# First version: hand-synchronised three-layer CIN with gathers, split-precision float32r matmuls and a top MLP

A Trainium2 kernel in raw Bass, reviewed for correctness before it was run.

## The reference

~~~python
import numpy as np
import jax
import jax.numpy as jnp
def _softmax(x, axis=-1):
    return jax.nn.softmax(x, axis=axis)
def _gelu(x):
    return jax.nn.gelu(x, approximate=True)
def _silu(x):
    return jax.nn.silu(x)
def _sigmoid(x):
    return jax.nn.sigmoid(x)
def _layernorm(x, axis=-1, eps=1e-05):
    m = jnp.mean(x, axis=axis, keepdims=True)
    v = jnp.var(x, axis=axis, keepdims=True)
    return (x - m) / jnp.sqrt(v + eps)
def _scatter_add(tgt, idx, src, axis=0):
    return tgt.at[idx].add(src)
def _segment_sum(src, seg, n):
    return jax.ops.segment_sum(src, seg, n)
kernel_name = 'mk_dlrm_tower_d1_rec_r8_eb191a'
def setup_inputs(seed: int=0):
    np.random.seed(seed)
    _w = jnp.asarray
    def _rec_inputs():
        import jax
        import jax.numpy as jnp
        _tk = jax.random.key(seed)
        dense_ctx = jax.random.normal(jax.random.fold_in(_tk, 190), (1024, 16), jnp.float32)
        ids = jnp.stack([jax.random.randint(jax.random.fold_in(_tk, 200 + f), (1024,), 0, v, jnp.int32) for f, v in enumerate([12500, 12500, 125000, 12500, 1000, 1250, 1250, 12500, 1250, 12500, 125000, 125000, 12500, 1000, 125000, 125000, 125000, 1000, 125000, 1250, 1250, 12500, 1000, 1000, 1000, 1000, 12500, 125000, 1250, 125000, 1000, 1250, 1000, 12500, 12500, 12500, 1250, 1250, 125000])], axis=1)
        tbl_0 = 0.05 * jax.random.normal(jax.random.fold_in(_tk, 500 + 0), (12500, 16), jnp.float32)
        tbl_1 = 0.05 * jax.random.normal(jax.random.fold_in(_tk, 500 + 1), (12500, 16), jnp.float32)
        tbl_2 = 0.05 * jax.random.normal(jax.random.fold_in(_tk, 500 + 2), (125000, 16), jnp.float32)
        tbl_3 = 0.05 * jax.random.normal(jax.random.fold_in(_tk, 500 + 3), (12500, 16), jnp.float32)
        tbl_4 = 0.05 * jax.random.normal(jax.random.fold_in(_tk, 500 + 4), (1000, 16), jnp.float32)
        tbl_5 = 0.05 * jax.random.normal(jax.random.fold_in(_tk, 500 + 5), (1250, 16), jnp.float32)
        tbl_6 = 0.05 * jax.random.normal(jax.random.fold_in(_tk, 500 + 6), (1250, 16), jnp.float32)
        tbl_7 = 0.05 * jax.random.normal(jax.random.fold_in(_tk, 500 + 7), (12500, 16), jnp.float32)
        tbl_8 = 0.05 * jax.random.normal(jax.random.fold_in(_tk, 500 + 8), (1250, 16), jnp.float32)
        tbl_9 = 0.05 * jax.random.normal(jax.random.fold_in(_tk, 500 + 9), (12500, 16), jnp.float32)
        tbl_10 = 0.05 * jax.random.normal(jax.random.fold_in(_tk, 500 + 10), (125000, 16), jnp.float32)
        tbl_11 = 0.05 * jax.random.normal(jax.random.fold_in(_tk, 500 + 11), (125000, 16), jnp.float32)
        tbl_12 = 0.05 * jax.random.normal(jax.random.fold_in(_tk, 500 + 12), (12500, 16), jnp.float32)
        tbl_13 = 0.05 * jax.random.normal(jax.random.fold_in(_tk, 500 + 13), (1000, 16), jnp.float32)
        tbl_14 = 0.05 * jax.random.normal(jax.random.fold_in(_tk, 500 + 14), (125000, 16), jnp.float32)
        tbl_15 = 0.05 * jax.random.normal(jax.random.fold_in(_tk, 500 + 15), (125000, 16), jnp.float32)
        tbl_16 = 0.05 * jax.random.normal(jax.random.fold_in(_tk, 500 + 16), (125000, 16), jnp.float32)
        tbl_17 = 0.05 * jax.random.normal(jax.random.fold_in(_tk, 500 + 17), (1000, 16), jnp.float32)
        tbl_18 = 0.05 * jax.random.normal(jax.random.fold_in(_tk, 500 + 18), (125000, 16), jnp.float32)
        tbl_19 = 0.05 * jax.random.normal(jax.random.fold_in(_tk, 500 + 19), (1250, 16), jnp.float32)
        tbl_20 = 0.05 * jax.random.normal(jax.random.fold_in(_tk, 500 + 20), (1250, 16), jnp.float32)
        tbl_21 = 0.05 * jax.random.normal(jax.random.fold_in(_tk, 500 + 21), (12500, 16), jnp.float32)
        tbl_22 = 0.05 * jax.random.normal(jax.random.fold_in(_tk, 500 + 22), (1000, 16), jnp.float32)
        tbl_23 = 0.05 * jax.random.normal(jax.random.fold_in(_tk, 500 + 23), (1000, 16), jnp.float32)
        tbl_24 = 0.05 * jax.random.normal(jax.random.fold_in(_tk, 500 + 24), (1000, 16), jnp.float32)
        tbl_25 = 0.05 * jax.random.normal(jax.random.fold_in(_tk, 500 + 25), (1000, 16), jnp.float32)
        tbl_26 = 0.05 * jax.random.normal(jax.random.fold_in(_tk, 500 + 26), (12500, 16), jnp.float32)
        tbl_27 = 0.05 * jax.random.normal(jax.random.fold_in(_tk, 500 + 27), (125000, 16), jnp.float32)
        tbl_28 = 0.05 * jax.random.normal(jax.random.fold_in(_tk, 500 + 28), (1250, 16), jnp.float32)
        tbl_29 = 0.05 * jax.random.normal(jax.random.fold_in(_tk, 500 + 29), (125000, 16), jnp.float32)
        tbl_30 = 0.05 * jax.random.normal(jax.random.fold_in(_tk, 500 + 30), (1000, 16), jnp.float32)
        tbl_31 = 0.05 * jax.random.normal(jax.random.fold_in(_tk, 500 + 31), (1250, 16), jnp.float32)
        tbl_32 = 0.05 * jax.random.normal(jax.random.fold_in(_tk, 500 + 32), (1000, 16), jnp.float32)
        tbl_33 = 0.05 * jax.random.normal(jax.random.fold_in(_tk, 500 + 33), (12500, 16), jnp.float32)
        tbl_34 = 0.05 * jax.random.normal(jax.random.fold_in(_tk, 500 + 34), (12500, 16), jnp.float32)
        tbl_35 = 0.05 * jax.random.normal(jax.random.fold_in(_tk, 500 + 35), (12500, 16), jnp.float32)
        tbl_36 = 0.05 * jax.random.normal(jax.random.fold_in(_tk, 500 + 36), (1250, 16), jnp.float32)
        tbl_37 = 0.05 * jax.random.normal(jax.random.fold_in(_tk, 500 + 37), (1250, 16), jnp.float32)
        tbl_38 = 0.05 * jax.random.normal(jax.random.fold_in(_tk, 500 + 38), (125000, 16), jnp.float32)
        _rk = jax.random.fold_in(_tk, 7)
        W_top1 = 0.05 * jax.random.normal(jax.random.fold_in(_tk, 801), (400, 512), jnp.float32)
        W_top2 = 0.0441942 * jax.random.normal(jax.random.fold_in(_tk, 802), (512, 256), jnp.float32)
        W_top3 = 0.0625 * jax.random.normal(jax.random.fold_in(_tk, 803), (256, 1), jnp.float32)
        b_top1 = jnp.zeros((512,), jnp.float32)
        b_top2 = jnp.zeros((256,), jnp.float32)
        return (dense_ctx, ids, tbl_0, tbl_1, tbl_2, tbl_3, tbl_4, tbl_5, tbl_6, tbl_7, tbl_8, tbl_9, tbl_10, tbl_11, tbl_12, tbl_13, tbl_14, tbl_15, tbl_16, tbl_17, tbl_18, tbl_19, tbl_20, tbl_21, tbl_22, tbl_23, tbl_24, tbl_25, tbl_26, tbl_27, tbl_28, tbl_29, tbl_30, tbl_31, tbl_32, tbl_33, tbl_34, tbl_35, tbl_36, tbl_37, tbl_38, W_top1, b_top1, W_top2, b_top2, W_top3)
    dense_ctx, ids, tbl_0, tbl_1, tbl_2, tbl_3, tbl_4, tbl_5, tbl_6, tbl_7, tbl_8, tbl_9, tbl_10, tbl_11, tbl_12, tbl_13, tbl_14, tbl_15, tbl_16, tbl_17, tbl_18, tbl_19, tbl_20, tbl_21, tbl_22, tbl_23, tbl_24, tbl_25, tbl_26, tbl_27, tbl_28, tbl_29, tbl_30, tbl_31, tbl_32, tbl_33, tbl_34, tbl_35, tbl_36, tbl_37, tbl_38, W_top1, b_top1, W_top2, b_top2, W_top3 = _rec_inputs()
    def _L0_rec_setup():
        import jax, jax.numpy as jnp
        import numpy as np
        B, F0, D = (256, 39, 16)
        CROSS = [128, 128, 128]
        key = jax.random.key(seed)
        k0, k1, k2, k3 = jax.random.split(key, 4)
        inputs = jax.random.normal(k0, (B, F0, D), dtype=jnp.float32)
        f0 = jax.random.normal(k1, (F0 * F0, CROSS[0]), dtype=jnp.float32) * 0.05
        f1 = jax.random.normal(k2, (CROSS[0] * F0, CROSS[1]), dtype=jnp.float32) * 0.05
        f2 = jax.random.normal(k3, (CROSS[1] * F0, CROSS[2]), dtype=jnp.float32) * 0.05
        return {'inputs': inputs, 'f0': f0, 'f1': f1, 'f2': f2}
    _L0_rec_all = _L0_rec_setup()
    _L0_rec_in = {k: v for k, v in _L0_rec_all.items() if k in ('f0', 'f1', 'f2')}
    del _L0_rec_all
    return {'dense_ctx': dense_ctx, 'ids': ids, 'tbl_0': tbl_0, 'tbl_1': tbl_1, 'tbl_2': tbl_2, 'tbl_3': tbl_3, 'tbl_4': tbl_4, 'tbl_5': tbl_5, 'tbl_6': tbl_6, 'tbl_7': tbl_7, 'tbl_8': tbl_8, 'tbl_9': tbl_9, 'tbl_10': tbl_10, 'tbl_11': tbl_11, 'tbl_12': tbl_12, 'tbl_13': tbl_13, 'tbl_14': tbl_14, 'tbl_15': tbl_15, 'tbl_16': tbl_16, 'tbl_17': tbl_17, 'tbl_18': tbl_18, 'tbl_19': tbl_19, 'tbl_20': tbl_20, 'tbl_21': tbl_21, 'tbl_22': tbl_22, 'tbl_23': tbl_23, 'tbl_24': tbl_24, 'tbl_25': tbl_25, 'tbl_26': tbl_26, 'tbl_27': tbl_27, 'tbl_28': tbl_28, 'tbl_29': tbl_29, 'tbl_30': tbl_30, 'tbl_31': tbl_31, 'tbl_32': tbl_32, 'tbl_33': tbl_33, 'tbl_34': tbl_34, 'tbl_35': tbl_35, 'tbl_36': tbl_36, 'tbl_37': tbl_37, 'tbl_38': tbl_38, 'W_top1': W_top1, 'b_top1': b_top1, 'W_top2': W_top2, 'b_top2': b_top2, 'W_top3': W_top3, 'L0_rec_f0': _L0_rec_in['f0'], 'L0_rec_f1': _L0_rec_in['f1'], 'L0_rec_f2': _L0_rec_in['f2']}
def reference(dense_ctx, ids, tbl_0, tbl_1, tbl_2, tbl_3, tbl_4, tbl_5, tbl_6, tbl_7, tbl_8, tbl_9, tbl_10, tbl_11, tbl_12, tbl_13, tbl_14, tbl_15, tbl_16, tbl_17, tbl_18, tbl_19, tbl_20, tbl_21, tbl_22, tbl_23, tbl_24, tbl_25, tbl_26, tbl_27, tbl_28, tbl_29, tbl_30, tbl_31, tbl_32, tbl_33, tbl_34, tbl_35, tbl_36, tbl_37, tbl_38, W_top1, b_top1, W_top2, b_top2, W_top3, L0_rec_f0, L0_rec_f1, L0_rec_f2):
    import jax
    import jax.numpy as jnp
    def _L0_rec_ref(inputs, f0, f1, f2):
        import jax, jax.numpy as jnp
        import numpy as np
        B, F0, D = (256, 39, 16)
        CROSS = [128, 128, 128]
        filters = [f0, f1, f2]
        x0 = inputs
        xk = inputs
        outs = []
        for W in filters:
            b, f, d = x0.shape
            g = xk.shape[1]
            z = jnp.einsum('bfd,bgd->bfgd', x0, xk).reshape(b, f * g, d)
            cur = jnp.einsum('bpd,pm->bmd', z, W)
            outs.append(cur)
            xk = cur
        result = jnp.concatenate(outs, axis=1)
        return jnp.sum(result, axis=-1)
    e = jnp.stack([tbl_0[ids[:, 0]], tbl_1[ids[:, 1]], tbl_2[ids[:, 2]], tbl_3[ids[:, 3]], tbl_4[ids[:, 4]], tbl_5[ids[:, 5]], tbl_6[ids[:, 6]], tbl_7[ids[:, 7]], tbl_8[ids[:, 8]], tbl_9[ids[:, 9]], tbl_10[ids[:, 10]], tbl_11[ids[:, 11]], tbl_12[ids[:, 12]], tbl_13[ids[:, 13]], tbl_14[ids[:, 14]], tbl_15[ids[:, 15]], tbl_16[ids[:, 16]], tbl_17[ids[:, 17]], tbl_18[ids[:, 18]], tbl_19[ids[:, 19]], tbl_20[ids[:, 20]], tbl_21[ids[:, 21]], tbl_22[ids[:, 22]], tbl_23[ids[:, 23]], tbl_24[ids[:, 24]], tbl_25[ids[:, 25]], tbl_26[ids[:, 26]], tbl_27[ids[:, 27]], tbl_28[ids[:, 28]], tbl_29[ids[:, 29]], tbl_30[ids[:, 30]], tbl_31[ids[:, 31]], tbl_32[ids[:, 32]], tbl_33[ids[:, 33]], tbl_34[ids[:, 34]], tbl_35[ids[:, 35]], tbl_36[ids[:, 36]], tbl_37[ids[:, 37]], tbl_38[ids[:, 38]]], axis=1)
    z = _L0_rec_ref(e, L0_rec_f0, L0_rec_f1, L0_rec_f2)
    z = z.reshape(z.shape[0], -1)
    h = jnp.concatenate([z, dense_ctx], axis=1)
    h = jnp.maximum(h @ W_top1 + b_top1, 0.0)
    h = jnp.maximum(h @ W_top2 + b_top2, 0.0)
    y = h @ W_top3
    return y
_drawn_inputs = setup_inputs
def setup_inputs(seed=0):
    import zlib
    import numpy as np
    out = dict(_drawn_inputs(seed))
    spreads = {'b_top1': (0.0, 0.566), 'b_top2': (0.0, 0.1)}
    factors = {'tbl_0': 4.454,
     'tbl_1': 4.719,
     'tbl_2': 4.728,
     'tbl_3': 5.007,
     'tbl_4': 4.876,
     'tbl_5': 4.884,
     'tbl_6': 4.847,
     'tbl_7': 4.815,
     'tbl_8': 4.935,
     'tbl_9': 4.569,
     'tbl_10': 5.1,
     'tbl_11': 4.552,
     'tbl_12': 4.261,
     'tbl_13': 4.464,
     'tbl_14': 4.4,
     'tbl_15': 4.824,
     'tbl_16': 5.047,
     'tbl_17': 4.797,
     'tbl_18': 5.097,
     'tbl_19': 4.865,
     'tbl_20': 4.922,
     'tbl_21': 4.914,
     'tbl_22': 4.447,
     'tbl_23': 4.604,
     'tbl_24': 4.557,
     'tbl_25': 4.516,
     'tbl_26': 4.786,
     'tbl_27': 5.022,
     'tbl_28': 4.66,
     'tbl_29': 4.95,
     'tbl_30': 4.858,
     'tbl_31': 4.302,
     'tbl_32': 4.796,
     'tbl_33': 4.766,
     'tbl_34': 4.292,
     'tbl_35': 4.626,
     'tbl_36': 4.879,
     'tbl_37': 4.841,
     'tbl_38': 4.907,
     'L0_rec_f1': 5.15,
     'L0_rec_f2': 8.0}
    for name, (base, spread) in spreads.items():
        noise = np.random.default_rng([zlib.crc32(name.encode()), seed]).standard_normal(out[name].shape)
        drawn = base * np.exp(spread * noise) if base else spread * noise
        out[name] = jnp.asarray(drawn.astype(out[name].dtype))
    for name, factor in factors.items():
        out[name] = (out[name] * factor).astype(out[name].dtype)
    return out
~~~

## The kernel

A first version; none has passed the check yet.

The kernel computes the whole recommendation tower on one core: 39 embedding gathers, three CIN layers and a three-layer MLP, for eight quads of 128 samples. Layer 1 uses the symmetry of the pairs through cyclic shifts. Layer 2 splits its operands into float32r high and low parts and shares the weighted sum between ScalarE, VectorE and GpSimd. Layer 3 is folded into per-sample sums. All five engines run their own loop, and the next tile's layer 1 and the previous quad's top layers are interleaved with layer 2 under explicit semaphores.

~~~python
import concourse.bass as bass
from concourse import mybir
from contextlib import ExitStack
FP32 = mybir.dt.float32
F32R = mybir.dt.float32r
I32 = mybir.dt.int32
ALU = mybir.AluOpType
ACT = mybir.ActivationFunctionType
AX = mybir.AxisListType
B, F, D, H = 1024, 39, 16, 128
N1, N2, ND = 512, 256, 16
P = 128
BLK_B = P // D
TILE_B = 4 * BLK_B
QUADS = B // P
TILES, BLOCKS = 4, 16
COLS = 4 * P
REP = 3
ONE = REP * F
HI = ONE + 1
LO = HI + F
ROW = LO + F
FX = F + 1
SHIFTS = [*range(1, F // 2 + 1), 0]
PAIRK = (len(SHIFTS) + REP - 1) // REP
LAST_ROWS = (len(SHIFTS) - REP * (PAIRK - 1)) * F
PIECES = 10
A_PIECES = [1, 3, 6, 8]
D_PIECES = [q for q in range(PIECES) if q not in A_PIECES]
D_OPS = sum(min(4, F - 4 * q) for q in D_PIECES)
A_F = 4 * len(A_PIECES)
ACC = 4
PARTS = A_F + ACC
TREE = 5
D_BANKS, A_BANKS = 3, 2
S_TA, S_TS = 1, 3
S_SEL = [6 + 4 * k for k in range(PAIRK)]
S_PAIR = [9 + 4 * k for k in range(PAIRK)]
S_L3, S_H1, S_H2, S_Y = 20, 24, 27, 30
def g_slots(tile):
    return {8: -2, 18: -1, (33 if tile == 0 else 28): 0, 38: 1}
GATHER_PER_BLOCK = 4
def cin_kernel(nc, t, tables, out):
    ctx = ExitStack()
    with ctx:
        def sb(name, shape, dt=FP32):
            return ctx.enter_context(nc.sbuf_tensor(name, shape, dt))
        def bank(name):
            return ctx.enter_context(nc.psum_tensor(name, [P, 512], FP32))
        def sem(name):
            return ctx.enter_context(nc.semaphore(name))
        ident = sb("ident", [P, P])
        blockmask = sb("blockmask", [P, BLK_B])
        sel_raw = sb("sel_raw", [2 * F, PAIRK * REP * F])
        sel = sb("sel", [2 * F, PAIRK, REP * F], F32R)
        w0 = sb("w0", [REP * F, PAIRK, H])
        w0_swapped = sb("w0_swapped", [REP * F, PAIRK, H])
        w1 = sb("w1", [P, F, H])
        w1_hi = sb("w1_hi", [P, F * H], F32R)
        w1_lo = sb("w1_lo", [P, F * H], F32R)
        w2 = sb("w2", [P, F, H])
        wt1 = sb("wt1", [P, 3, N1])
        wt1_dense = sb("wt1_dense", [ND, N1])
        wt2 = sb("wt2", [P, N1 // P, N2])
        wt3 = sb("wt3", [P, N2 // P])
        bt1 = sb("bt1", [P, N1 // P])
        bt2 = sb("bt2", [P, N2 // P])
        dense = sb("dense", [ND, B])
        ids = sb("ids", [P, QUADS, F], I32)
        emb = sb("emb", [P, F, D])
        emb_rows = sb("emb_rows", [P, D, ROW])
        x_cols = [sb(f"x_cols{i}", [P, 4, ROW]) for i in range(TILES)]
        x_rep = sb("x_rep", [REP * F, COLS])
        x_parts = sb("x_parts", [2 * F, COLS], F32R)
        pairs = [sb(f"pairs{i}", [REP * F, COLS]) for i in range(2)]
        cur1_hi = [sb(f"cur1_hi{i}", [P, COLS], F32R) for i in range(2)]
        cur1_lo = [sb(f"cur1_lo{i}", [P, COLS], F32R) for i in range(2)]
        parts = [sb(f"parts{i}", [P, PARTS, H]) for i in range(2)]
        cur2 = [sb(f"cur2_{i}", [P, H]) for i in range(2)]
        x_diag = [sb(f"x_diag{i}", [P, FX, BLK_B]) for i in range(2)]
        G = sb("G", [P, TILES, FX, TILE_B])
        sum1 = sb("sum1", [P, B])
        sum3 = sb("sum3", [P, P])
        h1 = sb("h1", [P, N1 // P, P])
        h2 = sb("h2", [P, N2 // P, P])
        y = sb("y", [1, B])
        l2d = [bank(f"l2d{i}") for i in range(D_BANKS)]
        l2a = [bank(f"l2a{i}") for i in range(A_BANKS)]
        xbank = bank("xbank")
        cur1_bank = bank("cur1_bank")
        gbank = bank("gbank")
        x_rows = t["x_rows"]
        const_loaded = sem("const_loaded")
        w0_loaded = sem("w0_loaded")
        w1_loaded = sem("w1_loaded")
        top_loaded = sem("top_loaded")
        ids_loaded = sem("ids_loaded")
        sel_ready = sem("sel_ready")
        w0_ready = sem("w0_ready")
        w1_hi_ready = sem("w1_hi_ready")
        w1_lo_ready = sem("w1_lo_ready")
        gathered = sem("gathered")
        rows_copied = sem("rows_copied")
        rows_low = sem("rows_low")
        rows_stored = sem("rows_stored")
        ones_set = sem("ones_set")
        x_loaded = [sem(f"x_loaded{i}") for i in range(TILES)]
        transposed = sem("transposed")
        x_rep_ready = sem("x_rep_ready")
        x_parts_ready = sem("x_parts_ready")
        selected = sem("selected")
        pairs_ready = sem("pairs_ready")
        pairs_used = sem("pairs_used")
        cur1_hi_ready = sem("cur1_hi_ready")
        cur1_lo_ready = sem("cur1_lo_ready")
        sum1_ready = sem("sum1_ready")
        l2d_ready = sem("l2d_ready")
        l2a_ready = sem("l2a_ready")
        acc_done = sem("acc_done")
        prod_done = sem("prod_done")
        tree_done = sem("tree_done")
        x_diag_ready = sem("x_diag_ready")
        g_ready = sem("g_ready")
        g_copied = sem("g_copied")
        l3_ready = sem("l3_ready")
        l3_copied = sem("l3_copied")
        h1_ready = sem("h1_ready")
        h1_copied = sem("h1_copied")
        h2_ready = sem("h2_ready")
        h2_copied = sem("h2_copied")
        y_ready = sem("y_ready")
        y_copied = sem("y_copied")
        out_stored = sem("out_stored")
        block = ctx.enter_context(nc.Block())
        def wait(eng, s, value):
            if not isinstance(value, int) or value > 0:
                eng.wait_ge(s, value)
        def value(eng, v):
            if not isinstance(v, int):
                eng.compute_val(v)
            return v
        def over_quads(eng, quad):
            quad(0, True, False)
            with eng.Fori(1, QUADS - 1) as u:
                quad(u, False, False)
            quad(QUADS - 1, False, True)
        @block.sync
        def _(sp):
            sp.dma_start(ids[:], t["ids"].rearrange("(u p) f -> p u f", p=P)).then_inc(ids_loaded, 16)
            sp.dma_start(w1[:], t["w1"].rearrange("(f g) m -> g f m", g=H)).then_inc(w1_loaded, 16)
            sp.dma_start(ident[:], t["ident"]).then_inc(const_loaded, 16)
            sp.dma_start(blockmask[:], t["blockmask"]).then_inc(const_loaded, 16)
            sp.dma_start(sel_raw[:], t["sel"]).then_inc(const_loaded, 16)
            whole = REP * F * (PAIRK - 1)
            for dst, src, rows in ((w0, t["w0"], LAST_ROWS), (w0_swapped, t["w0_swapped"], LAST_ROWS - F)):
                sp.dma_start(dst[:, 0:PAIRK - 1, :],
                             src[0:whole, :].rearrange("(k p) m -> p k m", p=REP * F)).then_inc(w0_loaded, 16)
                sp.dma_start(dst[0:rows, PAIRK - 1, :], src[whole:whole + rows, :]).then_inc(w0_loaded, 16)
            def store_rows(u):
                row, copied = value(sp, u * (P * D)), value(sp, u + 1)
                sp.wait_ge(rows_copied, copied)
                sp.wait_ge(rows_low, copied)
                sp.dma_start(x_rows[bass.ds(row, P * D), :].rearrange("(b d) r -> b (d r)", d=D),
                             emb_rows[:].rearrange("p d r -> p (d r)")).then_inc(rows_stored, 16)
            def load_tile(u, i):
                row = value(sp, u * (P * D) + i * COLS)
                diag_used = value(sp, (u - 1) * BLOCKS + 4 * (i + 1))
                weighed = value(sp, ((u - 1) * BLOCKS + 4 * (i + 1)) * len(A_PIECES))
                stored = value(sp, (u + 1) * 16)
                wait(sp, x_diag_ready, diag_used)
                wait(sp, prod_done, weighed)
                wait(sp, rows_stored, stored)
                sp.dma_start(x_cols[i][:], x_rows[bass.ds(row, COLS), :].rearrange("(j c) r -> c j r", c=P)
                             ).then_inc(x_loaded[i], 16)
            store_rows(0)
            load_tile(0, 0)
            load_tile(0, 1)
            sp.dma_start(w2[:], t["w2"].rearrange("(f g) m -> g f m", g=H)).then_inc(top_loaded, 16)
            sp.dma_start(wt1[:], t["wt1"][0:3 * P, :].rearrange("(k p) n -> p k n", p=P)).then_inc(top_loaded, 16)
            sp.dma_start(wt1_dense[:], t["wt1"][3 * P:3 * P + ND, :]).then_inc(top_loaded, 16)
            sp.dma_start(wt2[:], t["wt2"].rearrange("(k p) n -> p k n", p=P)).then_inc(top_loaded, 16)
            sp.dma_start(wt3[:], t["wt3"]).then_inc(top_loaded, 16)
            sp.dma_start(bt1[:], t["bt1"]).then_inc(top_loaded, 16)
            sp.dma_start(bt2[:], t["bt2"]).then_inc(top_loaded, 16)
            sp.dma_start(dense[:], t["dense"]).then_inc(top_loaded, 16)
            def quad(u, first, last):
                load_tile(u, 2)
                load_tile(u, 3)
                if not last:
                    store_rows(u + 1)
                    load_tile(u + 1, 0)
                    load_tile(u + 1, 1)
            over_quads(sp, quad)
            sp.wait_ge(y_copied, QUADS)
            sp.dma_start(out, y[:]).then_inc(out_stored, 16)
            sp.wait_ge(out_stored, 16)
        @block.gpsimd
        def _(pool):
            def gather(u, f):
                pool.indirect_dma_start(
                    emb[:, f, :], None, tables[f],
                    bass.IndirectOffsetOnAxis(ap=next_ids[:, f:f + 1], axis=0)).then_inc(gathered, 16)
            def add_parts(u, n):
                g, v, c = u * BLOCKS + n, parts[n % 2], cur2[n % 2]
                pool.wait_ge(prod_done, (g + 1) * len(A_PIECES))
                pool.wait_ge(acc_done, (g + 1) * D_OPS)
                wait(pool, g_ready, g - 1)
                steps = [(v[:, 0:10], v[:, 0:10], v[:, 10:20]), (v[:, 0:5], v[:, 0:5], v[:, 5:10]),
                         (v[:, 0:2], v[:, 0:2], v[:, 2:4]), (v[:, 0], v[:, 0], v[:, 1]), (c[:], v[:, 0], v[:, 4])]
                for i, (o, a, b) in enumerate(steps):
                    if i:
                        pool.wait_ge(tree_done, g * TREE + i)
                    pool.tensor_tensor(o, a, b, ALU.add).then_inc(tree_done, 1)
            next_ids = sb("next_ids", [P, F], I32)
            ids_moved = sem("ids_moved")
            def move_ids(u):
                pool.tensor_copy(next_ids[:], ids[:, u, :]).then_inc(ids_moved, 1)
                pool.wait_ge(ids_moved, u + 1)
            pool.memset(emb_rows[:, :, ONE:ONE + 1], 1.0).then_inc(ones_set, 1)
            pool.wait_ge(ids_loaded, 16)
            move_ids(0)
            for f in range(F):
                gather(0, f)
            def quad(u, first, last):
                for n in range(BLOCKS):
                    if not last:
                        if n == 0:
                            pool.wait_ge(gathered, (u + 1) * F * 16)
                            pool.wait_ge(rows_copied, u + 1)
                            pool.wait_ge(rows_low, u + 1)
                            move_ids(u + 1)
                    add_parts(u, n)
                    if not last:
                        for f in range(GATHER_PER_BLOCK * n, min(F, GATHER_PER_BLOCK * (n + 1))):
                            gather(u + 1, f)
            over_quads(pool, quad)
        @block.scalar
        def _(act):
            def copy_rows(u):
                act.wait_ge(gathered, (u + 1) * F * 16)
                wait(act, rows_stored, u * 16)
                src = emb[:].rearrange("p f d -> p d f")
                for r in range(REP):
                    nc.scalar.activation(emb_rows[:, :, r * F:(r + 1) * F], src, ACT.Copy)
                nc.scalar.activation(emb_rows[:, :, HI:LO].bitcast(F32R), src, ACT.Copy).then_inc(rows_copied, 1)
            def weigh_piece(u, n, q):
                g, i = u * BLOCKS + n, A_PIECES.index(q)
                k = g * len(A_PIECES) + i
                if i == 0:
                    wait(act, tree_done, (g - 1) * TREE)
                    act.wait_ge(x_loaded[n // 4], (u + 1) * 16)
                act.wait_ge(l2a_ready, k + 1)
                src = l2a[(n * len(A_PIECES) + i) % A_BANKS]
                for r in range(4):
                    f = 4 * q + r
                    last = nc.scalar.activation(parts[n % 2][:, 4 * i + r, :], src[:, r * H:(r + 1) * H], ACT.Copy,
                                                scale=x_cols[n // 4][:, n % 4, f:f + 1])
                last.then_inc(prod_done, 1)
            def copy_x_rep(tile):
                act.wait_ge(transposed, 2 * tile + 1)
                wait(act, pairs_ready, tile * PAIRK)
                nc.scalar.activation(x_rep[:], xbank[0:REP * F, :], ACT.Copy).then_inc(x_rep_ready, 1)
            def copy_x_parts(tile):
                act.wait_ge(transposed, 2 * tile + 2)
                wait(act, selected, tile * PAIRK)
                nc.scalar.activation(x_parts[:], xbank[0:2 * F, :], ACT.Copy).then_inc(x_parts_ready, 1)
            def copy_cur1_hi(tile, i):
                act.wait_ge(pairs_used, (tile + 1) * PAIRK)
                wait(act, l2d_ready, (tile - 1) * 4 * len(D_PIECES))
                nc.scalar.activation(cur1_hi[i % 2][:], cur1_bank[:], ACT.Copy).then_inc(cur1_hi_ready, 1)
            def copy_g(u, n):
                g = u * BLOCKS + n
                act.wait_ge(g_ready, g + 1)
                if n == 0:
                    wait(act, h1_ready, u)
                dst = G[:, n // 4, :, (n % 4) * BLK_B:(n % 4 + 1) * BLK_B]
                nc.scalar.activation(dst, gbank[:, 0:FX * BLK_B].rearrange("p (f b) -> p f b", b=BLK_B),
                                     ACT.Copy).then_inc(g_copied, 1)
            def copy_l3(u):
                act.wait_ge(l3_ready, u + 1)
                wait(act, h1_ready, u)
                nc.scalar.activation(sum3[:], gbank[:, 0:P], ACT.Copy).then_inc(l3_copied, 1)
            def relu(u, ready, used, dst, bias, done):
                act.wait_ge(ready, u + 1)
                wait(act, used, u)
                for m in range(dst.shape[1]):
                    last = nc.scalar.activation(dst[:, m, :], gbank[:, m * P:(m + 1) * P], ACT.Relu,
                                                bias=bias[:, m:m + 1])
                last.then_inc(done, 1)
            def relu1(u):
                relu(u, h1_ready, h2_ready, h1, bt1, h1_copied)
            def relu2(u):
                relu(u, h2_ready, y_ready, h2, bt2, h2_copied)
            def copy_y(u):
                act.wait_ge(y_ready, u + 1)
                nc.scalar.activation(y[:, bass.ds(u * P, P)], gbank[0:1, 0:P], ACT.Copy).then_inc(y_copied, 1)
            act.wait_ge(w1_loaded, 16)
            nc.scalar.activation(w1_hi[:], w1[:].rearrange("p f m -> p (f m)"), ACT.Copy).then_inc(w1_hi_ready, 1)
            act.wait_ge(ones_set, 1)
            copy_rows(0)
            copy_x_rep(0)
            copy_x_parts(0)
            copy_cur1_hi(0, 0)
            act.wait_ge(top_loaded, 8 * 16)
            def quad(u, first, last):
                for i in range(TILES):
                    tile, more = u * TILES + i, not (last and i == TILES - 1)
                    gs = g_slots(i)
                    for s in range(4 * PIECES):
                        n, q = 4 * i + s // PIECES, s % PIECES
                        if q in A_PIECES:
                            weigh_piece(u, n, q)
                        if more and s == S_TA:
                            copy_x_rep(tile + 1)
                        if more and s == S_TS:
                            copy_x_parts(tile + 1)
                        if s in gs:
                            b = 4 * i + gs[s]
                            if b >= 0:
                                copy_g(u, b)
                            elif not first:
                                copy_g(u - 1, BLOCKS + b)
                        if i == 0 and not first:
                            if s == S_L3 + 1:
                                copy_l3(u - 1)
                            if s == S_H1 + 1:
                                relu1(u - 1)
                            if s == S_H2 + 1:
                                relu2(u - 1)
                            if s == S_Y + 1:
                                copy_y(u - 1)
                        if i == 2 and s == 34 and not last:
                            copy_rows(u + 1)
                        if more and s == S_PAIR[-1] + 1:
                            copy_cur1_hi(tile + 1, i + 1)
            over_quads(act, quad)
            u = QUADS - 1
            copy_g(u, BLOCKS - 2)
            copy_g(u, BLOCKS - 1)
            copy_l3(u)
            relu1(u)
            relu2(u)
            copy_y(u)
        @block.vector
        def _(dve):
            def low_rows(u):
                dve.wait_ge(rows_copied, u + 1)
                nc.vector.tensor_tensor(emb_rows[:, :, LO:ROW], emb[:].rearrange("p f d -> p d f"),
                                        emb_rows[:, :, HI:LO], ALU.subtract).then_inc(rows_low, 1)
            def sum_piece(u, n, q):
                g, i = u * BLOCKS + n, D_PIECES.index(q)
                if i == 0:
                    wait(dve, tree_done, (g - 1) * TREE)
                    dve.wait_ge(x_loaded[n // 4], (u + 1) * 16)
                dve.wait_ge(l2d_ready, g * len(D_PIECES) + i + 1)
                src = l2d[(n * len(D_PIECES) + i) % D_BANKS]
                for r in range(min(4, F - 4 * q)):
                    f, e = 4 * q + r, 4 * i + r
                    acc = parts[n % 2][:, A_F + r, :]
                    x = x_cols[n // 4][:, n % 4, f:f + 1]
                    if i == 0:
                        nc.vector.tensor_scalar(acc, src[:, r * H:(r + 1) * H], x, None, ALU.mult
                                                ).then_inc(acc_done, 1)
                    else:
                        if r % 2 == 0:
                            dve.wait_ge(acc_done, g * D_OPS + min(e + 2 - ACC, D_OPS))
                        nc.vector.scalar_tensor_tensor(acc, src[:, r * H:(r + 1) * H], x, acc, ALU.mult, ALU.add
                                                       ).then_inc(acc_done, 1)
            def make_pairs(tile, k):
                rows = REP * F if k < PAIRK - 1 else LAST_ROWS
                g = tile * PAIRK + k
                if k == 0:
                    dve.wait_ge(x_rep_ready, tile + 1)
                dve.wait_ge(selected, g + 1)
                wait(dve, pairs_used, g - 1)
                nc.vector.tensor_tensor(pairs[k % 2][0:rows, :], xbank[0:rows, :], x_rep[0:rows, :], ALU.mult
                                        ).then_inc(pairs_ready, 1)
            def take_cur1(tile, col, i):
                dve.wait_ge(cur1_hi_ready, tile + 1)
                nc.vector.tensor_tensor(cur1_lo[i % 2][:], cur1_bank[:], cur1_hi[i % 2][:].bitcast(FP32),
                                        ALU.subtract).then_inc(cur1_lo_ready, 1)
                nc.vector.tensor_reduce(sum1[:, bass.ds(col, TILE_B)],
                                        cur1_bank[:].rearrange("p (b d) -> p b d", d=D), AX.X, ALU.add
                                        ).then_inc(sum1_ready, 1)
            def make_x_diag(u, n):
                g = u * BLOCKS + n
                wait(dve, g_ready, g - 1)
                x = x_cols[n // 4][:, n % 4, ONE - F:ONE + 1]
                nc.vector.tensor_tensor(x_diag[n % 2][:], x.unsqueeze(2).to_broadcast([P, FX, BLK_B]),
                                        blockmask[:].unsqueeze(1).to_broadcast([P, FX, BLK_B]), ALU.mult
                                        ).then_inc(x_diag_ready, 1)
            dve.wait_ge(const_loaded, 3 * 16)
            nc.vector.tensor_copy(sel[:].rearrange("p k m -> p (k m)"), sel_raw[:]).then_inc(sel_ready, 1)
            dve.wait_ge(w0_loaded, 4 * 16)
            nc.vector.tensor_tensor(w0[:, 0:PAIRK - 1, :], w0[:, 0:PAIRK - 1, :], w0_swapped[:, 0:PAIRK - 1, :],
                                    ALU.add)
            rows = LAST_ROWS - F
            nc.vector.tensor_tensor(w0[0:rows, PAIRK - 1, :], w0[0:rows, PAIRK - 1, :],
                                    w0_swapped[0:rows, PAIRK - 1, :], ALU.add).then_inc(w0_ready, 1)
            dve.wait_ge(w1_hi_ready, 1)
            nc.vector.tensor_tensor(w1_lo[:], w1[:].rearrange("p f m -> p (f m)"), w1_hi[:].bitcast(FP32),
                                    ALU.subtract).then_inc(w1_lo_ready, 1)
            low_rows(0)
            for k in range(PAIRK):
                make_pairs(0, k)
            take_cur1(0, 0, 0)
            def quad(u, first, last):
                for i in range(TILES):
                    tile, more = u * TILES + i, not (last and i == TILES - 1)
                    for s in range(4 * PIECES):
                        n, q = 4 * i + s // PIECES, s % PIECES
                        if q in D_PIECES:
                            sum_piece(u, n, q)
                        if q == 5:
                            if n >= 1:
                                make_x_diag(u, n - 1)
                            elif not first:
                                make_x_diag(u - 1, BLOCKS - 1)
                        if more and s - 1 in S_SEL:
                            make_pairs(tile + 1, S_SEL.index(s - 1))
                        if more and s == S_PAIR[-1] + 2:
                            take_cur1(tile + 1, (tile + 1) * TILE_B, i + 1)
                        if i == 2 and s == 38 and not last:
                            low_rows(u + 1)
            over_quads(dve, quad)
            make_x_diag(QUADS - 1, BLOCKS - 1)
        @block.tensor
        def _(pe):
            def transpose_rep(tile, u, i):
                pe.wait_ge(x_loaded[i], (u + 1) * 16)
                wait(pe, pairs_ready, tile * PAIRK)
                for j in range(4):
                    last = nc.tensor.transpose(xbank[0:REP * F, j * P:(j + 1) * P], x_cols[i][:, j, 0:REP * F],
                                               ident[:])
                last.then_inc(transposed, 1)
            def transpose_parts(tile, i):
                pe.wait_ge(x_rep_ready, tile + 1)
                for j in range(4):
                    last = nc.tensor.transpose(xbank[0:2 * F, j * P:(j + 1) * P], x_cols[i][:, j, HI:ROW], ident[:])
                last.then_inc(transposed, 1)
            def select(tile, k):
                g = tile * PAIRK + k
                if k == 0:
                    pe.wait_ge(x_parts_ready, tile + 1)
                else:
                    pe.wait_ge(pairs_ready, g)
                rows = REP * F if k < PAIRK - 1 else LAST_ROWS
                nc.tensor.matmul(xbank[0:rows, :], sel[:, k, 0:rows], x_parts[:], start=True, stop=True
                                 ).then_inc(selected, 1)
            def sum_pairs(tile, k):
                g = tile * PAIRK + k
                pe.wait_ge(pairs_ready, g + 1)
                if k == 0:
                    wait(pe, cur1_lo_ready, tile)
                    wait(pe, sum1_ready, tile)
                rows = REP * F if k < PAIRK - 1 else LAST_ROWS
                nc.tensor.matmul(cur1_bank[:], w0[0:rows, k, :], pairs[k % 2][0:rows, :], start=k == 0,
                                 stop=k == PAIRK - 1).then_inc(pairs_used, 1)
            def layer2_piece(u, n, q):
                g, on_d = u * BLOCKS + n, q in D_PIECES
                width = min(4, F - 4 * q) * H
                if on_d:
                    i = D_PIECES.index(q)
                    k = n * len(D_PIECES) + i
                    dst = l2d[k % D_BANKS]
                    back = i - D_BANKS
                    wait(pe, acc_done, g * D_OPS + 4 * (back + 1) if back >= 0 else
                         (g - 1) * D_OPS + min(4 * (back + len(D_PIECES) + 1), D_OPS))
                else:
                    i = A_PIECES.index(q)
                    k = n * len(A_PIECES) + i
                    dst = l2a[k % A_BANKS]
                    wait(pe, prod_done, g * len(A_PIECES) + i + 1 - A_BANKS)
                lo, hi = cur1_lo[n // 4 % 2], cur1_hi[n // 4 % 2]
                cols = slice(n % 4 * P, (n % 4 + 1) * P)
                ws = slice(4 * q * H, 4 * q * H + width)
                nc.tensor.matmul(dst[:, 0:width], hi[:, cols], w1_hi[:, ws], start=True, stop=False)
                nc.tensor.matmul(dst[:, 0:width], hi[:, cols], w1_lo[:, ws], start=False, stop=False)
                nc.tensor.matmul(dst[:, 0:width], lo[:, cols], w1_hi[:, ws], start=False, stop=True
                                 ).then_inc(l2d_ready if on_d else l2a_ready, 1)
            def make_g(u, n):
                g = u * BLOCKS + n
                pe.wait_ge(tree_done, (g + 1) * TREE)
                pe.wait_ge(x_diag_ready, g + 1)
                wait(pe, g_copied, g)
                if n == 0:
                    wait(pe, y_copied, u)
                nc.tensor.matmul(gbank[:, 0:FX * BLK_B], cur2[n % 2][:], x_diag[n % 2][:].rearrange("p f b -> p (f b)"),
                                 start=True, stop=True).then_inc(g_ready, 1)
            def layer3(u):
                pe.wait_ge(g_copied, (u + 1) * BLOCKS)
                for f in range(F):
                    last = nc.tensor.matmul(gbank[:, 0:P], w2[:, f, :], G[:, :, f, :], start=f == 0, stop=f == F - 1)
                last.then_inc(l3_ready, 1)
            def top1(u):
                pe.wait_ge(l3_copied, u + 1)
                pe.wait_ge(sum1_ready, (u + 1) * TILES)
                for m in range(N1 // P):
                    dst, ms = gbank[:, m * P:(m + 1) * P], slice(m * P, (m + 1) * P)
                    nc.tensor.matmul(dst, wt1[:, 0, ms], sum1[:, bass.ds(u * P, P)], start=True, stop=False)
                    nc.tensor.matmul(dst, wt1[:, 1, ms], G[:, :, F, :], start=False, stop=False)
                    nc.tensor.matmul(dst, wt1[:, 2, ms], sum3[:], start=False, stop=False)
                    last = nc.tensor.matmul(dst, wt1_dense[:, ms], dense[:, bass.ds(u * P, P)], start=False, stop=True)
                last.then_inc(h1_ready, 1)
            def top2(u):
                pe.wait_ge(h1_copied, u + 1)
                for m in range(N2 // P):
                    for k in range(N1 // P):
                        last = nc.tensor.matmul(gbank[:, m * P:(m + 1) * P], wt2[:, k, m * P:(m + 1) * P], h1[:, k, :],
                                                start=k == 0, stop=k == N1 // P - 1)
                last.then_inc(h2_ready, 1)
            def top3(u):
                pe.wait_ge(h2_copied, u + 1)
                for k in range(N2 // P):
                    last = nc.tensor.matmul(gbank[0:1, 0:P], wt3[:, k:k + 1], h2[:, k, :], start=k == 0,
                                            stop=k == N2 // P - 1)
                last.then_inc(y_ready, 1)
            pe.wait_ge(const_loaded, 3 * 16)
            transpose_rep(0, 0, 0)
            transpose_parts(0, 0)
            pe.wait_ge(sel_ready, 1)
            pe.wait_ge(w0_ready, 1)
            for k in range(PAIRK):
                select(0, k)
                sum_pairs(0, k)
            pe.wait_ge(w1_hi_ready, 1)
            pe.wait_ge(w1_lo_ready, 1)
            pe.wait_ge(top_loaded, 8 * 16)
            def quad(u, first, last):
                for i in range(TILES):
                    tile, more = u * TILES + i, not (last and i == TILES - 1)
                    nu, ni = (u, i + 1) if i < TILES - 1 else (u + 1, 0)
                    gs = g_slots(i)
                    pe.wait_ge(cur1_hi_ready, tile + 1)
                    pe.wait_ge(cur1_lo_ready, tile + 1)
                    for s in range(4 * PIECES):
                        n, q = 4 * i + s // PIECES, s % PIECES
                        layer2_piece(u, n, q)
                        if more and s == S_TA:
                            transpose_rep(tile + 1, nu, ni)
                        if more and s == S_TS:
                            transpose_parts(tile + 1, ni)
                        if more and s in S_SEL:
                            select(tile + 1, S_SEL.index(s))
                        if more and s in S_PAIR:
                            sum_pairs(tile + 1, S_PAIR.index(s))
                        if s in gs:
                            b = 4 * i + gs[s]
                            if b >= 0:
                                make_g(u, b)
                            elif not first:
                                make_g(u - 1, BLOCKS + b)
                        if i == 0 and not first:
                            if s == S_L3:
                                layer3(u - 1)
                            if s == S_H1:
                                top1(u - 1)
                            if s == S_H2:
                                top2(u - 1)
                            if s == S_Y:
                                top3(u - 1)
            over_quads(pe, quad)
            u = QUADS - 1
            make_g(u, BLOCKS - 2)
            make_g(u, BLOCKS - 1)
            layer3(u)
            top1(u)
            top2(u)
            top3(u)
def kernel(**inputs):
    import numpy as np
    import concourse.bacc as bacc
    from concourse.bass_utils import run_bass_kernel_spmd
    i = np.arange(F)
    w0 = np.asarray(inputs["L0_rec_f0"])
    rows = np.concatenate([i * F + (i + s) % F for s in SHIFTS])
    swapped = np.concatenate([(i + s) % F * F + i for s in SHIFTS[:-1]])
    sel = np.zeros((2, F, PAIRK * REP * F), np.float32)
    for n, s in enumerate(SHIFTS):
        sel[:, (i + s) % F, n * F + i] = 1.0
    blockmask = np.repeat(np.eye(BLK_B, dtype=np.float32), D, axis=0)
    def by_partition(v):
        return np.ascontiguousarray(np.asarray(v).reshape(-1, P).T)
    arrays = {
        "ids": np.asarray(inputs["ids"]),
        "w0": w0[rows], "w0_swapped": w0[swapped],
        "w1": np.asarray(inputs["L0_rec_f1"]), "w2": np.asarray(inputs["L0_rec_f2"]),
        "wt1": np.asarray(inputs["W_top1"]), "bt1": by_partition(inputs["b_top1"]),
        "wt2": np.asarray(inputs["W_top2"]), "bt2": by_partition(inputs["b_top2"]),
        "wt3": by_partition(inputs["W_top3"]),
        "dense": np.ascontiguousarray(np.asarray(inputs["dense_ctx"]).T),
        "ident": np.eye(P, dtype=np.float32), "blockmask": blockmask, "sel": sel.reshape(2 * F, -1),
    }
    for f in range(F):
        arrays[f"tbl_{f}"] = np.asarray(inputs[f"tbl_{f}"])
    nc = bacc.Bacc("TRN2", target_bir_lowering=False, num_devices=1)
    t = {k: nc.dram_tensor(f"in_{k}", v.shape, mybir.dt.from_np(v.dtype), kind="ExternalInput").ap()
         for k, v in arrays.items()}
    t["x_rows"] = nc.dram_tensor("x_rows", (B * D, ROW), FP32, kind="Internal").ap()
    out = nc.dram_tensor("out", (1, B), FP32, kind="ExternalOutput").ap()
    cin_kernel(nc, t, [t[f"tbl_{f}"] for f in range(F)], out)
    r = run_bass_kernel_spmd(nc, [{f"in_{k}": v for k, v in arrays.items()}], core_ids=[0])
    return r.results[0]["out"].reshape(B, 1)
~~~

## The check

The check is the build for the chip, then a run in the instruction-level simulator with its race detector on. The run must end, and the outputs must be finite and agree with the reference within bounds. The ways it can end:

A. it passes
B. a data race: two accesses to the same memory (SBUF, PSUM or DRAM) that nothing orders, a PSUM bank conflict among them
C. a semaphore race: a wait that different increments can meet, or an increment or clear that is not ordered with a wait and can change what the wait sees
D. deadlock or hang: instructions wait on each other for ever, whether the build finds the cycle, the simulator stops, or the run times out
E. NaN or inf turns up in an output or on the way
F. wrong values: finite, but they differ from the reference by more than the check allows
G. a read of memory that was never written or still holds another tile's data, or an access out of bounds
H. the build refuses the kernel: no space, an operand or instruction that the hardware rules do not allow, or a check of the builder such as low-precision accumulation
I. the chip stops the program with an error

## The review, before the run

**Algebra and layouts.**
- Shifts 1..19 cover all 741 unordered pairs of 39 fields, and shift 0 comes last without a swap. `whole` is 702, so the tails are 78 rows of `w0` and 39 of `w0_swapped`, as loaded and added.
- `x_cols` holds (b, d) on partitions. `ONE - F:ONE + 1` gives the third replica plus the ones column, so G's row 39 is sum2.
- The tree 20→10→5 leaves slots 0..4, and its last three steps fold them all.

**xbank.** `transpose_rep` waits for `pairs_ready` of all earlier tiles, and `transpose_parts` for `x_rep_ready`. `select` waits for `x_parts_ready` or the preceding `make_pairs`. Every reader is finished before each overwrite.

**pairs.** The index is `k % 2` and PAIRK is 7, so k=6 and the next tile's k=0 share buffer 0. `wait(dve, pairs_used, g - 1)` alone is one short there. `make_pairs` also waits `selected >= g+1`, and that select follows `sum_pairs(tile, 6)` on TensorE, which completes in order (the Trainium skill, "TensorE: Matmul & The Clock Gate"). Closed.

**l2d and l2a.** Six D pieces over three banks give bank i%3. For i<3 the PE wait targets 16, 20 and 23 of the previous block's 23 ops. For i≥3 it targets 4, 8 and 12 of the current block. The l2a wait is two pieces back. All match the reads.

**Accumulators.** For even r the DVE waits `e - 2` ops, which covers the earlier writes of acc r and r+1. At e=22 it needs op 18 and waits for 20. `tree_done >= (g-1)*5` frees `parts[n % 2]` for both writers.

**cur1_hi and cur1_lo.** `(tile-1)*24` D pieces means tile-2 is finished. Piece 9 is a D piece and the last of its block, so the A pieces are covered too. `sum_pairs` at k=0 waits for both DVE readers of `cur1_bank`, which themselves followed the ScalarE read.

**cur2, x_diag, gbank, G.** Pool and DVE wait `g_ready >= g-1`, so the matmul two blocks back is done. On gbank, layer3, top1, top2 and top3 each wait for the preceding ScalarE copy, and `make_g(u,0)` waits for `y_copied`. G is rewritten only after `h1_ready >= u`.

**Deadlock.** In tile 0, `make_g(u,0)` moves to s=33. DVE's `make_x_diag(2)`, its next dependant, is at s=35, and its `make_x_diag(0)` was at s=15. Pool's block 2 waits on that matmul, but nobody needs block 2's tree before block 4. Gathers end after Pool block 9, while ScalarE needs them in block 11. `load_tile(u,3)` needs the diagonal made at quad u's own s=5, well before its use. No cycle found, and the tail calls emit blocks 14 and 15.

**DMA semaphores.** const 3, w0 4, top 8 and 39 gathers are all awaited at full totals. The next gather batch starts only after the previous total and both `emb` readers. `rows_stored` and `x_loaded` never have two DMAs in flight. `x_rows` rows are written once and loaded after `rows_stored`.

**Uninitialised data.** The last `w0` chunk, the 384-wide piece 9 and the 78-row `select` are read only where written. The ones column is ordered by `ones_set`.

**Numerics.** hi·hi, hi·lo and lo·hi drop only lo·lo. The select sums the high and low parts of x. The other matmuls are fp32.

**Build.** PSUM uses exactly eight banks. SBUF adds up to 212,244 bytes per partition, about 212,352 with 32-byte padding, against about 212,992 usable (the Trainium skill, "SBUF — State Buffer"). It fits, with roughly 640 bytes spare. Other build exposures are float32r `select` with 117 stationary columns, three-dimensional moving operands `G[:, :, f, :]` against a flat output, `ACT.Copy` with a pointer scale, and `next_ids` allocated inside the Pool body.

The least trusted place is this build side: the SBUF margin and the operand forms. The semaphore scheme closes everywhere it was traced.

A 0.64, B 0.06, C 0.03, D 0.05, E 0.01, F 0.05, G 0.02, H 0.12, I 0.02

Forecast: A

## The result

The version passed the check.

## Why

The run ended with no race, no hang and values within bounds, so every ordering below held in the simulator. Which line carries each one comes from reading, since no run with a line removed is shown.

**pairs.** There are seven pair groups per tile (PAIRK is 7) and two buffers, so k=6 and the next tile's k=0 both use buffer 0. `wait(dve, pairs_used, g - 1)` is one short there. The gap is closed on the DVE's own stream. `take_cur1` stands between the two `make_pairs` calls and waits `cur1_hi_ready`. ScalarE raises that only after `act.wait_ge(pairs_used, (tile + 1) * PAIRK)`. TensorE's order closes it a second time: the next `select`, which that `make_pairs` awaits, follows `sum_pairs(tile, 6)`.

**gbank and the slot 33.** In tile 0 of a later quad, TensorE runs layer3, top1, top2 and top3 of the previous quad at s = 20, 24, 27 and 30. `make_g(u, 0)` comes after them, at s = 33, and waits `y_copied` for u. With the ordinary slot 28 it would stand before `top3(u - 1)` in the same stream. It would then wait for a copy of a result that TensorE had not yet produced, and from u = 1 the kernel would hang (not run).

**Accumulation groups in gbank.** `top1` and `top2` put several column slices into one bank, each opened with `start=k == 0` or `start=True`. The Trainium skill, "PSUM — Partial Sum Buffer", says that an opening matmul clears the written-bits of the whole bank over the quadrants it writes, and leaves the data. Here m is the outer loop, so each slice is complete before the next opens. With k outside and m inside, the second partial sum of every slice but the last opened would, on a chip, overwrite the first instead of adding to it (not run). The group in `cur1_bank` stays open over many slots, but no other matmul writes that bank.

**l2d and l2a.** Six D pieces use three banks. The waits of 16, 20 and 23 in the previous block, then 4, 8 and 12 in the current one, are exactly the ends of the pieces three back. The last piece has three fields, so the `min(..., D_OPS)` matters. Without it the wait would be 24 of 23, met only by an operation of the current block.

**Accumulators.** For even r, the wait of `e - 2` covers the previous writes of acc r and of acc r+1. One wait per two operations is therefore enough.

**x_cols.** `load_tile` waits for `x_diag_ready` and `prod_done` of the tile's last block. `make_x_diag` of a block runs during the next block, after all `sum_piece` calls of its own block, so it stands for all VectorE readers.

**DMA counts.** const 3, w0 4, top 8 and 39 gathers are awaited only at full totals. `rows_stored` and each `x_loaded` have one transfer in flight.

**Numbers.** Of the four products of high and low parts, the three layer-2 matmuls drop only lo·lo. The selection adds both parts of x. Layer 3 and the top are declared fp32.

The evidence does not settle the error margin or the SBUF room beyond the 212,244 bytes counted. It also does not show whether any wait is redundant.

## On a chip

The pass leaves open how float32r rounds on silicon, and whether one increment on the last of several VectorE or ScalarE instructions covers the earlier ones; the first `w0` addition, for example, carries no increment of its own. This rests on the code; no chip run is shown.

## The review in hindsight

The forecast was right. Its work with real numbers holds on a recount: the bank waits 16/20/23 and 4/8/12, the 23 operations per block, and the full DMA totals. The SBUF sum of 212,244 bytes is also correct.

Three places were thinner than they looked. For `pairs` the review saw that the wait is one short and closed it with TensorE's completion order. A firmer closure was in the DVE code: `take_cur1` waits `cur1_hi_ready`, which already implies `pairs_used` for the whole tile.

The gbank line checks the copies between layers, but not that `top1` and `top2` open several accumulation groups in one bank. The loop order that makes this safe is not mentioned.

The review notes that `make_g(u,0)` moves to s=33 without saying why. Slot 28 would stand before `top3` at s=30 and hang on `y_copied`.

It also did not list the instructions without an increment, such as the first `w0` addition and the first copies in `copy_rows`. Finally, the build exposures other than the SBUF sum were named and left open; only the check closed them.

## What to carry to other kernels

When the number of uses per trip is odd and the buffers alternate by index within the trip, check the wait at the trip boundary separately. If it is one short, look for a semaphore chain on the same engine before leaning on another engine's order. When matmul groups share a PSUM bank, check that each group is finished before the next opens. When two phases share a bank, compare their slots in the issuing engine's code order, because a wait placed in one engine's stream before the work that it depends on in that same stream hangs.
